# A change to a kernel

A Trainium2 kernel in raw Bass. Each change is traced through the code before it is run; then its result is given, and at the end why.

## The inputs

The reference program's inputs, by name, type and shape:

~~~text
L0_attn_x: float32 [1, 1024, 512]
L0_attn_wq_a: float32 [128, 512]
L0_attn_q_a_ln_w: float32 [128]
L0_attn_wq_b: float32 [4096, 128]
L0_attn_wkv_a: float32 [96, 512]
L0_attn_kv_a_ln_w: float32 [32]
L0_attn_wkv_b: float32 [6144, 32]
L0_attn_wo: float32 [512, 4096]
L0_ffn_gate_w: int32 [1376, 512]
L0_ffn_gate_s: float32 [1]
L0_ffn_up_w: int32 [1376, 512]
L0_ffn_up_s: float32 [1]
L0_ffn_down_w: int32 [512, 1376]
L0_ffn_down_s: float32 [1]
L0_c: float32 [1, 512]
L0_wmod: float32 [512, 3072]
~~~

## The kernel

This version passes the check below. Parts that the changes do not touch are left out, as marked.

~~~python
import concourse.bass as bass
from concourse import mybir
from concourse.alu_op_type import AluOpType as ALU
from contextlib import ExitStack
import math
import numpy as np
F32 = mybir.dt.float32
F32R = mybir.dt.float32r
BF16 = mybir.dt.bfloat16
I32 = mybir.dt.int32
ACT = mybir.ActivationFunctionType
AX = mybir.AxisListType
P = 128
S, D, H = 1024, 512, 32
R, L, HALF = 128, 32, 32
NOPE, VD = 64, 128
I = 1376
G, HG = 8, 4
KR = 2 * HALF + L
MASK_ROWS = P - KR - 1
KD = D // P
NS = S // P
QB = 512
# ... lines 24 to 28 left out
MASKED = -1e30
STEPS = [(qb, kt) for qb in range(NQB) for kt in range((qb + 1) * QB // P)]
NSTEP = len(STEPS)
ADDS = [s for s in range(NSTEP) if STEPS[s][1] > 0]
NADD = len(ADDS)
# ... lines 34 to 59 stand in the diff
def mask_rows():
# ... lines 61 to 72 stand in the diff
    m = 0.1 * math.log(128.0) + 1.0
    return (NOPE + 2 * HALF) ** -0.5 * m * m
def width(s):
    qb, kt = STEPS[s]
    return min(QB, (qb + 1) * QB - kt * P)
# ... lines 78 to 85 left out
DIAGONALS = [s for s in range(NSTEP) if first_tile(s) == STEPS[s][1]]
# ... lines 87 to 91 left out
    after = [s + 1 if s in held else s for s in range(NSTEP)]
# ... lines 93 to 100 left out
class Signals:
    def __init__(self, sem):
# ... lines 103 to 114 left out
        self.tr, self.hi, self.lo = sem("h_turned"), sem("h_high"), sem("h_low")
        self.pj, self.ss, self.rt, self.inv = sem("projected"), sem("squares"), sem("rms_roots"), sem("rms_inverse")
        self.rk, self.vr = sem("key_products"), sem("values_kept")
        self.cr, self.kr, self.t2 = sem("latents_read"), sem("key_made"), sem("latents_turned")
        self.qh, self.ql = sem("latents_high"), sem("latents_low")
# ... lines 120 to 134 stand in the diff
        self.mh, self.gt = sem("fold_high"), sem("gate_floor")
        self.ah, self.al, self.y, self.yr, self.yg = (
            sem("attn_high"), sem("attn_low"), sem("products"), sem("products_gated"), sem("residual"))
# ... lines 138 to 143 left out
        self.hh, self.hl = sem("hidden_high"), sem("hidden_low")
# ... lines 145 to 147 left out
class Memory:
    def __init__(self, nc):
        self.nc = nc
        self.at = 16512
        take = self.take
        self.ident = take("ident", [P, P])
# ... lines 154 to 167 left out
        self.Q = take("Q", [P, 2, 2, NQB, HG, QB], F32R)
# ... lines 169 to 171 left out
        rest = self.at
        self.KH = take("KH", [P, S], F32R)
        self.KL = take("KL", [P, S], F32R)
        self.V = take("V", [P, NS, L])
        late = self.at
# ... lines 177 to 180 left out
        big = self.at
        self.PR = take("PR", [P, 3, HG, QB])
        self.RD = take("RD", [P, QB])
# ... lines 184 to 191 stand in the diff
        self.WK = take("WK", [P, HG // 2, 2 * L])
        self.WF = take("WF", [P, 3 * P])
        self.WH = take("WH", [P, 3 * P], F32R)
# ... lines 195 to 211 stand in the diff
        self.WAL = take("WAL", [P, KD, ROWS], F32R)
        self.bias = take("bias", [P, ROWS], F32R)
# ... lines 214 to 216 left out
        self.lnkv = take("lnkv", [P, L])
        self.squares = take("squares", [P, 2, R + L])
        self.ms = take("ms", [P, 2, 2])
        self.rms = take("rms", [P, 2, 2])
        self.qn = take("qn", [P, 2, R])
# ... lines 222 to 227 stand in the diff
        self.hL = [low_early[:, st] for st in range(NS // 2)] + [low_late[:, st] for st in range(NS // 2)]
        self.at = queries + 4 * 2 * S * HG
        self.x = take("x_in", [P, NS, D])
        self.hH = take("hH", [P, NS, KD, P], F32R)
        assert self.at <= queries + 4 * 4 * S * HG
        self.at = late
        late_mod = [take(f"late_mod{n}", [P, KD, D]) for n in range(2)]
        assert self.at <= big
        self.at = loaded
        self.WVF = take("WV", [P, 2 * D])
        self.floor = take("floor", [P, 2, D])
        assert self.at <= folded_end
        self.at = late
        self.WI = take("WI", [P, 2, 2, KD, P], I32)
        self.DI = take("DI", [P, 2, D], I32)
        self.at = rotated
# ... lines 244 to 246 left out
        self.at = big
# ... lines 248 to 250 left out
        self.at = big
        self.DH = take("DH", [P, NCH, D], F32R)
        self.DL = take("DL", [P, NCH, D], F32R)
        self.at = rest
# ... lines 255 to 280 left out
    def take(self, name, shape, dt=F32):
        size = 2 if dt == BF16 else 4
        for n in shape[1:]:
            size *= n
        offset = self.at
        self.at += (size + 31) // 32 * 32
        assert self.at <= 229344, name
        return self.nc.alloc_sbuf_tensor_at(name, shape, dt, offset=offset)
    def hidden_part(self, hl, b):
        whole = self.Q[:, b, hl].rearrange("p f h q -> p (f h q)")
        lo = whole.shape[1] // 2 if b == 0 else 0
        return whole[:, lo:lo + NCH * P].rearrange("p (c n) -> p c n", n=P)
    def key_parts(self, b):
        return self.key[:, b].rearrange("p (n c) -> p c n", c=3)
    def slot(self, s):
        qb, kt = STEPS[s]
        return self.SUM[qb] if kt == 0 else self.PR[:, ADDS.index(s) % 2]
    def out_of(self, g, qb):
        return self.attn[:, g, qb * QB:(qb + 1) * QB]
QUERY_PLACES = [(0.10, ("w",), 0.8), (0.26, ("even", 0), 1.2),
                (0.29, ("odd", 0), 1.2), (0.34, ("lat", 0), 0.3), (0.36, ("low", 0), 0.9), (0.38, ("split", 0), 0.0),
# ... lines 302 to 319 stand in the diff
def window_table(w):
    places = []
    if w == G - 1:
        places += group_places(w, [(0.06 + 0.1 * m, ("fold", m), 1.3) for m in range(G)])
        places += group_places(w, [(0.3 + 0.3 * n, ("gate", n), 2.5) for n in range(2)])
        places += group_places(w, [(0.84 + 0.06 * st, ("high", st), 0.0) for st in range(2)])
        places += group_places(w, [(0.40 + 0.10 * d, ("mod", 2, d), 0.6) for d in range(KD)])
    else:
        places += group_places(w + 1, maxima_places(0.03, 0.76))
        if w < G - 2:
            places += group_places(w + 2, QUERY_PLACES)
# ... lines 331 to 333 left out
    places.sort(key=lambda x: x[0])
    table = []
    free = 0.0
    for n in range(NUNIT):
        place = (n + 1) / NUNIT
        for ago, s in SUMS[n]:
            if s in ADDS:
                free = max(free, place) + (HG * width(s) / 960 + 0.07) / WINDOW_US
        names = []
        while places and (n == NUNIT - 1 or max(places[0][0], free - SLACK) <= place):
            _, name, busy = places.pop(0)
            names.append(name)
            free = max(free, place) + busy / WINDOW_US
# ... lines 347 to 365 left out
FIRST_QUERIES = [[(kind, 0, hf) for kind in ("even", "odd", "lat", "low", "split")] for hf in range(2)]
FIRST_QUERIES[1].remove(("low", 0, 1))
FIRST_QUERIES[1].insert(3, ("w", 1))
MOD_STEPS = [("modstep", 0, n, k) for n in range(2) for k in range(KD)]
# ... lines 370 to 386 stand in the diff
RINGS = ((5, 6, 7), (3, 4, 5, 6, 7))
FIRST_BANK = 3
def side_turns():
    order = sum(INPUT_STEPS.values(), []) + FIRST_QUERIES[1] + FIRST_MAXIMA
# ... lines 391 to 393 left out
    order.append(("den", G - 1, 1))
    return {key: n for n, key in enumerate(key for key in order if key[0] in BANKED)}
TURN = side_turns()
DEN0 = {w: TURN[("den", w, 0)] for w in range(G)}
DEN1 = {w: TURN[("den", w, 1)] for w in range(G)}
def side_banks():
    last, banks = {}, []
    wide = {TURN[key] for key in FIRST_MAXIMA if key[0] in BANKED}
    for turn in range(len(TURN) + 2):
        bank = min(RINGS[turn in wide], key=lambda b: (last.get(b, -1), b))
        last[bank] = turn
# ... lines 405 to 407 left out
def bank_of(turn):
    return BANKS[turn]
# ... lines 410 to 415 left out
def freed(key):
    return uses(bank_of(TURN[key]), TURN[key]) + 1
def sp_program(nc, t, out, M, S_):
    sp = nc.sync
    def wait_free(engine, key):
        engine.wait_ge(S_.free[bank_of(TURN[key]) - FIRST_BANK], freed(key))
# ... lines 422 to 432 left out
    def send_queries(g, hf):
# ... lines 434 to 437 left out
        for h in range(HG):
            sp.dma_start(M.Q[0:KR, g % 2, :, hf, h, :].bitcast(F32),
                         M.TQ[h * L:(h + 1) * L, :, :, cols].bitcast(F32)).then_inc(S_.q[hf][h], 16)
    def send_first(hf, hl):
# ... lines 442 to 445 left out
        else:
            sp.wait_ge(S_.tl, hf + 1)
            wait_free(sp, ("lat", 0, hf))
        for h in range(HG):
            sp.dma_start(M.Q[0:KR, 0, hl, hf, h, :].bitcast(F32),
                         M.TQ[h * L:(h + 1) * L, :, hl, cols].bitcast(F32)).then_inc(
                             S_.q[hf][h] if hl == 0 else S_.qr[hf], 16)
    def send_maxima(g):
        wait_free(sp, ("rows", g))
# ... lines 455 to 470 stand in the diff
        sp.dma_start(M.WO[m % 2], t["wo"][m].rearrange("p (h d) -> p h d", h=HG)).then_inc(S_.wo[m % 2], 16)
    def load_gates(ch):
# ... lines 473 to 482 left out
    for st in range(NS):
        sp.dma_start(M.x[:, st, :], xt[:, st, :]).then_inc(S_.x[st], 16)
        if st == 0:
            load_columns(1)
            sp.dma_start(M.WA[:], t["wa"]).then_inc(S_.wa, 16)
            sp.dma_start(M.mask_raw[KR:P], t["mask_rows"]).then_inc(S_.mr, 16)
        if st == 2:
            sp.dma_start(M.rope_k[:], t["rope_k"]).then_inc(S_.rope, 16)
            for dst, name in ((M.lnkv, "lnkv"), (M.lnq, "lnq"), (M.ffn_s, "ffn_s")):
                sp.dma_start(dst[:], t[name]).then_inc(S_.small, 16)
# ... lines 493 to 498 left out
    send_mask_rows(0, M.KL[KR:P, :], S_.mk)
    send_mask_rows(1, M.KH[KR:P, :], S_.mk)
    for hl in range(2):
        send_mask_rows(2 + hl, M.Q[KR:P, 0, hl].rearrange("p f h q -> p (f h q)"), S_.mk)
    load_weights(1)
# ... lines 504 to 509 stand in the diff
        if w < G - 2:
            load_weights(w + 2)
# ... lines 512 to 521 stand in the diff
            for hf in range(2):
                for h in range(HG):
# ... lines 524 to 550 left out
    sp.wait_ge(S_.nd, 16 * G)
    sp.wait_ge(S_.st[0], 16 * NS // 2)
    sp.wait_ge(S_.st[1], 16 * (NS // 2 + 1))
def pe_program(nc, M, PS, S_):
    pe = nc.tensor
    def mod_rows(n, k):
        if k == 0:
            pe.wait_ge(S_.wm[4 + n], 16)
            pe.wait_ge(S_.scb, 1)
            pe.wait_ge(S_.lo, NS)
        ins = pe.matmul(PS[:, n, :], M.scb[:, k, :], M.mod_r[n][:, k, :], start=(k == 0), stop=(k == KD - 1))
        if k == KD - 1:
            ins.then_inc(S_.gp, 1)
    def shift_projected():
        pe.wait_ge(S_.wa, 16)
        pe.wait_ge(S_.tw, 1)
        for k in range(KD):
            ins = pe.matmul(PS[:, 5, 0:ROWS], M.twice[:, k, :], M.WA[:, k, :], start=(k == 0), stop=(k == KD - 1))
        ins.then_inc(S_.m, 1)
    def turn_inputs(st):
        b = st % 2
        pe.wait_ge(S_.xn, st + 1)
        if st >= 2:
            pe.wait_ge(S_.lo, st - 1)
        for d in range(KD):
            ins = pe.transpose(PS[:, b, d * P:(d + 1) * P], M.x[:, st, d * P:(d + 1) * P], M.ident[:])
        ins.then_inc(S_.tr, 1)
    def project_inputs(st):
# ... lines 579 to 583 left out
        if st == 0:
            pe.wait_ge(S_.lo, 1)
# ... lines 586 to 588 left out
        for n, (h, w) in enumerate(terms):
            if n == (2 if st == 0 else 1):
                pe.wait_ge(S_.wal, 1)
            if st > 0 and n == 2:
                pe.wait_ge(S_.lo, st + 1)
# ... lines 594 to 597 left out
        ins = pe.matmul(PS[:, 2 + b, 0:ROWS], M.oner[:], M.bias[:], start=False, stop=True)
        ins.then_inc(S_.pj, 1)
    def turn_latents(st):
# ... lines 601 to 607 left out
        pe.transpose(half[0:KR, P:2 * P], M.key[:, b, :], M.ident[:]).then_inc(S_.t2, 1)
    def side_bank(turn):
        bank = bank_of(turn)
        if uses(bank, turn) > 0:
            pe.wait_ge(S_.free[bank - FIRST_BANK], uses(bank, turn))
        return PS[:, bank, :]
    def fold_nope(g):
        bank = side_bank(TURN[("w", g)])
        pe.wait_ge(S_.w, 48 * (g + 1))
        for n in range(HG // 2):
            ins = pe.matmul(bank[:, 2 * n * L:2 * (n + 1) * L], M.WN[:, n, :], M.WK[:, n, :], start=True, stop=True)
        ins.then_inc(S_.side, 1)
    def project_queries(kind, g, hf):
        block = ("even", "odd", "lat").index(kind)
        cols = slice(hf * 512, hf * 512 + 512)
        bank = side_bank(TURN[(kind, g, hf)])
        pe.wait_ge(S_.wl, g + 1)
        if g == 0:
            pe.wait_ge(S_.ql, NS // 2 * (hf + 1))
        for k, (w, q) in enumerate(((M.WH, M.QNH), (M.WL, M.QNH), (M.WH, M.QNL))):
# ... lines 628 to 645 stand in the diff
        for h in range(HG):
            ins = pe.matmul(bank[h * L:(h + 1) * L, :], M.ones[:], M.SUM[qb][:, h, :], start=True, stop=True)
        ins.then_inc(S_.side, 1)
    def fold_values(m):
        bank = side_bank(TURN[("fold", G - 1, m)])
        pe.wait_ge(S_.wv, 16)
        pe.wait_ge(S_.wo[m % 2], 16 * (m // 2 + 1))
        for h in range(HG):
            ins = pe.matmul(bank[h * L:(h + 1) * L, :], M.WV[:, m, h, :], M.WO[m % 2][:, h, :], start=True, stop=True)
        ins.then_inc(S_.side, 1)
    def side(key):
        kind, g = key[0:2]
        if kind == "w":
            fold_nope(g)
        elif kind in ("even", "odd", "lat"):
# ... lines 661 to 674 left out
    def scores(w, s, i):
        qb, kt = STEPS[s]
        e = FIRST_EXP[s] + i // 2
        turn = NEXP * w + e
        if i % 2 == 0 and turn >= 2:
            pe.wait_ge(S_.p, turn - 1)
        ks = slice(kt * P, (kt + 1) * P)
        q0 = (first_tile(s) + i) * P - qb * QB
        qs = slice(q0, q0 + P)
        dst = PS[:, 2 * (turn % 2) + i % 2, :]
        diagonal = i == 0 and s in DIAGONALS
        if diagonal and s == 0:
# ... lines 687 to 693 stand in the diff
        if s == 0 and i == 0:
            pe.wait_ge(S_.nd, 16 * (w + 1))
        rows = P if diagonal else KR + 1
        ins = pe.matmul(dst, M.KH[0:rows, ks], M.Q[0:rows, w % 2, 1, qb, :, qs], start=False, stop=True)
        if i + 1 == EXPS[e][1] + EXPS[e][2]:
            ins.then_inc(S_.sc, 1)
    def values(w, s):
        qb, kt = STEPS[s]
        wd = width(s)
        pe.wait_ge(S_.p, NEXP * w + LAST_EXP[s] + 1)
        if kt == 0 and 2 * w + qb > 0:
            pe.wait_ge(S_.o, 2 * w + qb)
        for h in range(HG):
            ins = pe.matmul(PS[h * L:(h + 1) * L, 4, QB - wd:QB], M.V[:, kt, :], M.slot(s)[:, h, 0:wd],
                            start=(kt == 0), stop=(kt == blocks_of(qb) - 1))
        ins.then_inc(S_.pv, 1)
# ... lines 710 to 712 left out
    turn_inputs(1)
    for st in range(NS + 1):
# ... lines 715 to 721 stand in the diff
        if st > 0:
            turn_latents(st - 1)
        for key in INPUT_STEPS.get(st, ()):
            side(key)
    for key in FIRST_QUERIES[1]:
        side(key)
    pe.wait_ge(S_.cr, NS)
    for key in FIRST_MAXIMA:
        if key == ("part", 0, 0):
            keep_busy(2, 3)
        if key == ("rows", 0):
# ... lines 733 to 739 left out
    for bank in RINGS[1][:2]:
        pe.wait_ge(S_.free[bank - FIRST_BANK], uses(bank, len(TURN)))
# ... lines 742 to 751 left out
    def product_term(st, n):
# ... lines 753 to 760 left out
        for g in range(G):
            ins = pe.matmul(PS[:, out_bank(st), :], a[:, b, g, :], w[:, g, :], start=(n == 0 and g == 0),
                            stop=(n == 2 and g == G - 1))
        if n == 2:
            ins.then_inc(S_.y, 1)
    def turn_hidden(st):
# ... lines 767 to 770 left out
        for d in range(KD):
            ins = pe.transpose(PS[:, 1 + 2 * b, d * P:(d + 1) * P], M.xn2[:, b, d * P:(d + 1) * P], M.ident[:])
        ins.then_inc(S_.tr2, 1)
    for bank in RINGS[0]:
        pe.wait_ge(S_.free[bank - FIRST_BANK], uses(bank, len(TURN) - 1))
# ... lines 776 to 788 left out
    def gate_or_up(ch, hf, w):
        b, m = ch % 2, P if ch < NC else IT
        for n, (a, h) in enumerate(((M.FH, M.h2H), (M.FL, M.h2H), (M.FH, M.h2L))):
            for k in range(KD):
                ins = pe.matmul(PS[0:m, 4 * b + 2 * w + hf, :], a[b][:, w, k, 0:m],
# ... lines 794 to 797 left out
    def down(st):
# ... lines 799 to 801 left out
        for rest, chunks in ((0, range(NC)), (1, (NC,))):
# ... lines 803 to 806 left out
            for n, (a, w) in enumerate(((M.HH, M.DH), (M.HL, M.DH), (M.HH, M.DL))):
                for ch in chunks:
                    ins = pe.matmul(PS[:, 4 + b, :], a[b][0:k, ch, :], w[0:k, ch, :],
# ... lines 810 to 820 left out
    for bank in RINGS[0]:
# ... lines 822 to 838 left out
def act_program(nc, t, M, PS, S_):
# ... lines 840 to 848 left out
    def weights_modulated():
        act.wait_ge(S_.wa, 16)
        act.wait_ge(S_.mc, 1)
        for k in range(KD):
            ins = act.activation(M.WAH[:, k, :], M.WA[:, k, :], ACT.Copy, scale=M.mod_col[:, 0, k:k + 1])
        ins.then_inc(S_.wah, 1)
# ... lines 855 to 858 left out
    def h_high(st):
        act.wait_ge(S_.tr, st + 1)
        act.activation(M.hH[:, st].rearrange("p k n -> p (k n)"), PS[:, st % 2, :], ACT.Copy).then_inc(S_.hi, 1)
    def roots(st):
        b = st % 2
        bank = PS[:, 2 + b, :]
        act.wait_ge(S_.pj, st + 1)
# ... lines 866 to 873 left out
    def latents_high(st):
# ... lines 875 to 879 left out
        act.activation(M.KH[0:KR, cols], half[0:KR, P:2 * P], ACT.Copy).then_inc(S_.qh, 1)
    def weights_high(g):
        turn = TURN[("w", g)]
# ... lines 883 to 887 left out
        act.activation(M.WF[:, 0:2 * P], M.WP[:], ACT.Copy, scale=M.lnq[:]).then_inc(S_.wf, 1)
        act.wait_ge(S_.side, turn + 1)
        act.activation(M.WF[:, 2 * P:3 * P], PS[:, bank_of(turn), 0:P], ACT.Copy, scale=M.lnq[:]).then_inc(
            S_.free[bank_of(turn) - FIRST_BANK], 1)
        act.wait_ge(S_.wf, g + 1)
        act.wait_ge(S_.free[bank_of(TURN[("w", g)]) - FIRST_BANK], freed(("w", g)))
        act.activation(M.WH[:], M.WF[:], ACT.Copy).then_inc(S_.wh, 1)
    def queries_copied(kind, g, hf):
        turn = TURN[(kind, g, hf)]
        act.wait_ge(S_.side, turn + 1)
        act.wait_ge(S_.tl, 2 * g + hf - (1 if (g, hf) == (1, 0) else 0))
        act.activation(M.RT[:, ("even", "odd").index(kind), :], PS[:, bank_of(turn), :], ACT.Copy).then_inc(
            S_.free[bank_of(turn) - FIRST_BANK], 1)
    def latent_high(g, hf):
        turn = TURN[("lat", g, hf)]
        cols = slice(hf * 512, hf * 512 + 512)
        if g > 0:
            for h in range(HG):
                act.wait_ge(S_.q[hf][h], 16 * g)
        if g == 1:
# ... lines 908 to 932 stand in the diff
            for h in range(HG):
                act.wait_ge(S_.q[hf][h], 16 * g)
# ... lines 935 to 937 left out
        act.activation(M.TQ[:, 0:2, 0, cols], M.RE2 if (g, hf) == (0, 1) else M.RE, ACT.Copy).then_inc(S_.th, 1)
    def side(key):
        if key[0] == "w":
            weights_high(key[1])
        elif key[0] in ("even", "odd") and key[1] in HANDED:
            queries_copied(key[0], key[1], key[2])
        elif key[0] == "lat":
# ... lines 945 to 956 stand in the diff
        act.wait_ge(S_.no, 2 * (G - 1) + st * P // QB + 1)
        if st == 0:
            act.wait_ge(S_.side, TURN[("fold", G - 1, G - 1)] + 1)
        if st >= 2:
            act.wait_ge(S_.y, st - 1)
        act.activation(M.AH[:, st % 2], M.attn[:, :, st * P:(st + 1) * P], ACT.Copy).then_inc(S_.ah, 1)
    def exponentials(w, e):
        s, i, n = EXPS[e]
        qb, kt = STEPS[s]
        turn = NEXP * w + e
        act.wait_ge(S_.sc, turn + 1)
        if i == 0 and kt == 0:
            if w > 0:
                act.wait_ge(S_.side, (DEN0, DEN1)[qb][w - 1] + 1)
# ... lines 971 to 979 left out
    def empty(w, qb):
        act.wait_ge(S_.pv, NSTEP * w + (4 if qb == 0 else NSTEP))
        act.activation(M.out_of(w, qb), PS[:, 4, :], ACT.Copy).then_inc(S_.o, 1)
# ... lines 983 to 1003 left out
        for key in INPUT_STEPS.get(st, ()):
            side(key)
    for key in FIRST_QUERIES[1] + FIRST_MAXIMA:
# ... lines 1007 to 1022 left out
    def modulate2(st):
# ... lines 1024 to 1027 left out
        for d in range(KD):
            ins = act.activation(M.full2[:, b, d, :], PS[:, 1 + 2 * b, d * P:(d + 1) * P], ACT.Identity,
# ... lines 1030 to 1091 left out
def dve_program(nc, M, PS, S_):
# ... lines 1093 to 1108 left out
    def mod_first(n):
        dve.wait_ge(S_.silur, 1)
        dve.wait_ge(S_.wm[n], 16)
        for d in range(KD):
            ins = mod_column(n, d)
        ins.then_inc(S_.mc, 1)
    def shift_twice():
        dve.wait_ge(S_.mc, 2)
        dve.wait_ge(S_.one, 2)
        dve.tensor_copy(M.twice[:, :, 0:L + 1:L], M.mod_col[:, 1, :].unsqueeze(2).broadcast_to([P, KD, 2])).then_inc(S_.tw, 1)
# ... lines 1119 to 1121 left out
    def weights_rest():
        dve.wait_ge(S_.wah, 1)
        for k in range(KD):
            ins = dve.scalar_tensor_tensor(out=M.WAL[:, k, :], in0=M.WA[:, k, :], scalar=M.mod_col[:, 0, k:k + 1],
                                           in1=M.WAH[:, k, :].bitcast(F32), op0=ALU.mult, op1=ALU.subtract)
        ins.then_inc(S_.wal, 1)
    def shift_split():
# ... lines 1129 to 1131 left out
        low = M.bias[L:L + 1, :]
        dve.tensor_tensor(low, PS[L:L + 1, 5, 0:ROWS], low.bitcast(F32), ALU.subtract).then_inc(S_.bias, 1)
    def h_low(st):
        dve.wait_ge(S_.hi, st + 1)
        dve.tensor_tensor(M.hL[st].rearrange("p k n -> p (k n)"), PS[:, st % 2, :],
                          M.hH[:, st].rearrange("p k n -> p (k n)").bitcast(F32), ALU.subtract).then_inc(S_.lo, 1)
    def scale(st):
        b = st % 2
        bank = PS[:, 2 + b, :]
# ... lines 1141 to 1147 left out
        dve.tensor_tensor(M.rot[:, b, 1, :], bank[:, KV + L:ROWS], M.rope_k[:, st, 1, :], ALU.mult).then_inc(S_.rk, 1)
# ... lines 1149 to 1160 left out
    def even(g, hf):
        turn = TURN[("even", g, hf)]
        cols = slice(hf * 512, hf * 512 + 512)
        half = 2 * g + hf
        dve.wait_ge(S_.side, turn + 1)
# ... lines 1166 to 1169 left out
        dve.tensor_tensor(rt[:, 3, :], PS[:, bank_of(turn), :], M.sin[:, cols], ALU.mult).then_inc(S_.free[bank_of(turn) - FIRST_BANK], 1)
    def odd(g, hf):
        turn = TURN[("odd", g, hf)]
        cols = slice(hf * 512, hf * 512 + 512)
        dve.wait_ge(S_.side, turn + 1)
        rt = M.RT2 if (g, hf) == (0, 1) else M.RT
        dve.tensor_tensor(rt[:, 1, :], PS[:, bank_of(turn), :], M.sin[:, cols], ALU.mult)
        dve.tensor_tensor(rt[:, 2, :], PS[:, bank_of(turn), :], M.cos[:, cols], ALU.mult).then_inc(S_.free[bank_of(turn) - FIRST_BANK], 1)
        if (g, hf) == (0, 0):
            for kind in ("even", "odd"):
                dve.wait_ge(S_.free[bank_of(TURN[(kind, g, hf)]) - FIRST_BANK], freed((kind, g, hf)))
            dve.tensor_tensor(rt[:, 0, :], rt[:, 0, :], rt[:, 1, :], ALU.subtract).then_inc(S_.re, 1)
            dve.tensor_tensor(rt[:, 3, :], rt[:, 2, :], rt[:, 3, :], ALU.add).then_inc(S_.re, 1)
    def latent(g, hf):
        turn = TURN[("lat", g, hf)]
        cols = slice(hf * 512, hf * 512 + 512)
        dve.wait_ge(S_.lh, 2 * g + hf + 1)
# ... lines 1187 to 1211 stand in the diff
        if 2 * w + qb > 0:
            dve.wait_ge(S_.no, 2 * w + qb)
        dve.transpose(M.RD[:], PS[:, bank_of(turn), :]).then_inc(S_.free[bank_of(turn) - FIRST_BANK], 1)
    def invert(w, qb):
        half = 2 * w + qb
        dve.wait_ge(S_.free[bank_of((DEN0, DEN1)[qb][w]) - FIRST_BANK], freed(("den", w, qb)))
        dve.reciprocal(M.inverse[:], M.RD[:].rearrange("p (n l) -> p n l", l=L)[:, :, 0]).then_inc(S_.rd, 1)
        dve.wait_ge(S_.rd, 2 * half + 1)
        dve.transpose(M.RD[:].rearrange("p (n l) -> p n l", l=L),
                      M.inverse[:].unsqueeze(2).broadcast_to([P, QB // L, L])).then_inc(S_.rd, 1)
    def fold_copied(m):
        turn = TURN[("fold", G - 1, m)]
        dve.wait_ge(S_.side, turn + 1)
        if m == 0:
            dve.wait_ge(S_.sc, NEXP * (G - 1))
        dve.tensor_copy(M.MH[:, m, :], PS[:, bank_of(turn), :]).then_inc(S_.mh, 1)
        dve.wait_ge(S_.mh, m + 1)
        dve.tensor_tensor(M.ML[:, m, :], PS[:, bank_of(turn), :], M.MH[:, m, :].bitcast(F32),
                          ALU.subtract).then_inc(S_.free[bank_of(turn) - FIRST_BANK], 1)
    def floor_gate(n):
        gate = (M.gate_a, M.gate_b)[n]
        size, twice = M.floor[:, 0, :], M.floor[:, 1, :]
        dve.scalar_tensor_tensor(out=size, in0=gate[:], scalar=-1.0, in1=gate[:], op0=ALU.mult, op1=ALU.max).then_inc(S_.gt, 1)
        dve.tensor_scalar(twice, gate[:], 0.0, 2.0, ALU.is_ge, ALU.mult).then_inc(S_.gt, 1)
        dve.wait_ge(S_.gt, 4 * n + 2)
        dve.tensor_scalar(size, size, FLOOR, None, ALU.max).then_inc(S_.gt, 1)
        dve.wait_ge(S_.gt, 4 * n + 3)
        dve.scalar_tensor_tensor(out=gate[:], in0=twice, scalar=-1.0, in1=size, op0=ALU.add, op1=ALU.mult).then_inc(S_.gt, 1)
        dve.wait_ge(S_.gt, 4 * n + 4)
    def side(key):
        kind, g = key[0:2]
        if kind == "even" and g not in HANDED:
            even(g, key[2])
        elif kind == "odd" and g not in HANDED:
# ... lines 1246 to 1255 stand in the diff
            mod_late(key[2], key[3])
        elif kind == "den":
            sums_copied(g, key[2])
        elif kind == "inv":
            invert(g, key[2])
        elif kind == "fold":
            fold_copied(key[2])
        elif kind == "gate":
            floor_gate(key[2])
    def add(w, s):
        qb, kt = STEPS[s]
# ... lines 1267 to 1277 left out
    for k in range(KD):
        ins = dve.tensor_scalar(M.scb[:, k, :].rearrange("p (n l) -> p n l", l=L),
                                M.ones[:].unsqueeze(1).broadcast_to([P, P // L, L]), M.silu_c[:, k:k + 1], None, ALU.mult)
    ins.then_inc(S_.scb, 1)
# ... lines 1282 to 1314 left out
        for key in INPUT_STEPS.get(st, ()):
            side(key)
    for key in FIRST_QUERIES[1] + FIRST_MAXIMA:
# ... lines 1318 to 1393 left out
    def hidden_low(st, rest):
        b = st % 2
        dve.wait_ge(S_.hh, 2 * st + 1 + rest)
        if not rest:
            dve.tensor_tensor(M.HL[b][:, 0:NC, :], M.wide[:, :, st * P:(st + 1) * P], M.HH[b][:, 0:NC, :].bitcast(F32),
                              ALU.subtract).then_inc(S_.hl, 1)
        else:
            dve.tensor_tensor(M.HL[b][0:IT, NC, :], M.hid_rest[0:IT, st * P:(st + 1) * P],
                              M.HH[b][0:IT, NC, :].bitcast(F32), ALU.subtract).then_inc(S_.hl, 1)
# ... lines 1403 to 1430 left out
def pool_program(nc, M, S_):
    pool = nc.gpsimd
    pool.memset(M.ident[:], 0.0).then_inc(S_.const, 1)
# ... lines 1434 to 1437 left out
    pool.affine_select(out=M.ident[:], in_=M.ident[:], compare_op=ALU.not_equal, fill=1.0,
                       base=0, pattern=[[-1, P]], channel_multiplier=1).then_inc(S_.const, 1)
    pool.wait_ge(S_.const, 5)
    pool.memset(M.oner[:].bitcast(F32), 1.0).then_inc(S_.one, 1)
    pool.wait_ge(S_.one, 1)
# ... lines 1443 to 1454 stand in the diff
    def keys(st):
        b = st % 2
# ... lines 1457 to 1466 left out
    def rotate(g, hf):
        for kind in ("even", "odd"):
            pool.wait_ge(S_.free[bank_of(TURN[(kind, g, hf)]) - FIRST_BANK], freed((kind, g, hf)))
# ... lines 1470 to 1472 left out
    def rotate_even(g, hf):
        cols = slice(hf * 512, hf * 512 + 512)
        half = 2 * (g - 1) + hf
        pool.wait_ge(S_.free[bank_of(TURN[("even", g, hf)]) - FIRST_BANK], freed(("even", g, hf)))
# ... lines 1477 to 1479 left out
    def rotate_odd(g, hf):
        cols = slice(hf * 512, hf * 512 + 512)
        half = 2 * (g - 1) + hf
        pool.wait_ge(S_.free[bank_of(TURN[("odd", g, hf)]) - FIRST_BANK], freed(("odd", g, hf)))
        pool.tensor_tensor(M.RT[:, 2, :], M.RT[:, 1, :], M.cos[:, cols], ALU.mult).then_inc(S_.rp, 1)
        pool.wait_ge(S_.rp, 4 * half + 3)
        pool.tensor_tensor(M.RT[:, 1, :], M.RT[:, 1, :], M.sin[:, cols], ALU.mult).then_inc(S_.rp, 1)
    def rotated_sum(g, hf):
# ... lines 1488 to 1499 stand in the diff
            pool.wait_ge(S_.free[bank_of(TURN[("lat", g, hf)]) - FIRST_BANK], freed(("lat", g, hf)))
        pool.wait_ge(S_.th, 2 * g + hf + 1)
# ... lines 1502 to 1506 left out
        pool.tensor_tensor(M.out_of(w, qb), M.out_of(w, qb), M.RD[:], ALU.mult).then_inc(S_.no, 1)
    def side(key):
# ... lines 1509 to 1516 stand in the diff
            rotate_odd(g, key[2])
        elif kind == "sum":
            rotated_sum(g, key[2])
        elif kind == "odd" and (g, key[2]) != (0, 0):
            rotate(g, key[2])
        elif kind == "rest" or kind == "split" and (g, key[2]) != (0, 0):
            split_low(g, key[2])
        elif kind == "norm":
# ... lines 1525 to 1530 left out
        for key in INPUT_STEPS.get(st, ()):
            side(key)
    for key in FIRST_QUERIES[1] + FIRST_MAXIMA:
# ... lines 1534 to 1560 left out
def build(nc, t, out):
    with ExitStack() as top:
        S_ = Signals(lambda name: top.enter_context(nc.semaphore(name)))
        PS = top.enter_context(nc.psum_tensor("PS", [P, 8, 512], F32))
        M = Memory(nc)
# ... lines 1566 to 1571 left out
def rotary_tables():
    dim, base, factor, orig = 2 * HALF, 10000.0, 128.0, 1024
    def corr(r):
        return dim * math.log(orig / (r * 2 * math.pi)) / (2 * math.log(base))
    low, high = max(math.floor(corr(32.0)), 0), min(math.ceil(corr(1.0)), dim - 1)
    hi = high + 0.001 if low == high else float(high)
    ramp = np.clip((np.arange(dim // 2, dtype=np.float32) - low) / (hi - low), 0.0, 1.0)
    keep = 1.0 - ramp
# ... lines 1580 to 1632 left out
~~~

## The check

Each version is built for the chip and then run in the instruction-level simulator with its race detector on. The run must end, and the outputs must be finite and agree with the reference within bounds. A version can fail by a data race, a semaphore race, a deadlock, NaN or inf, wrong values, a read of memory that it has not written, or a refusal by the build. The simulator fills memory that was never written with NaN and refuses most reads of bytes that still belong to an earlier tile.

## Change 1, to the kernel above

~~~diff
--- before.py
+++ after.py
@@ -34,26 +34,12 @@
 ROWS = R + KR + 2 * HALF
 KV = R + 2 * HALF
 COLUMN_PARTS, ROW_PARTS = [1, 0, 4, 3], [2, 5]
-def maxima_parts():
-    earlier = []
-    for qt in (3, 2, 1, 4, 5, 6, 7):
-        for lo in range(0, qt * P, 512):
-            w = min(512, qt * P - lo)
-            n = 512 // w
-            earlier += [(qt, lo, w, h, n) for h in range(0, HG, n)]
-    parts = []
-    for k, part in enumerate(earlier):
-        parts.append(part)
-        qt = len(parts) - 1 - k
-        if qt < NS and k >= 2 + qt * (len(earlier) - 5) / NS:
-            parts.append((qt, qt * P, P, 0, HG))
-    return parts
-PARTS = maxima_parts()
+PARTS = [(qt, kt) for qt in range(NS) for kt in range(qt + 1)]
 HANDED = (1,)
 def is_diagonal(k):
-    return PARTS[k][1] == PARTS[k][0] * P
+    return PARTS[k][0] == PARTS[k][1]
 def mask_levels():
-    sizes = [2] * (MASK_ROWS * 2 - 3) + [3] * 3
+    sizes = [4] * (MASK_ROWS - 3) + [5] * 3
     starts = [sum(sizes[:n]) for n in range(len(sizes))]
     assert sum(sizes) == P - 1
     return list(zip(starts, sizes))
@@ -61,12 +47,17 @@
     k = np.zeros((2, L, P), np.float32)
     q = np.zeros((2, L, P), np.float32)
     for n, (start, size) in enumerate(mask_levels()):
-        hide, keep = (30, 45) if size == 2 else (20, 32)
-        row = (n // MASK_ROWS, 1 + n % MASK_ROWS)
+        hide, keep, near = (20, 32, 4) if size == 4 else (16, 23, 0)
+        row, at = 1 + n, 0
         for i in range(size):
-            q[row + (start + i,)] = -2.0 ** (hide - i * (hide + keep))
-            k[row + (start + 1 + i,)] = 2.0 ** (i * (hide + keep))
-        k[row + (slice(start + size + 1, P),)] = 2.0 ** ((size - 1) * (hide + keep))
+            if i > 0:
+                at += hide + (keep if i % 2 == 0 else near)
+            q[0, row, start + i] = -2.0 ** (hide - at)
+            if i % 2 == 0:
+                q[1, row, start + i] = -2.0 ** (hide - at)
+            else:
+                k[0, row, start + 1 + i:] = 2.0 ** at
+            k[1, row, start + 1 + i:] = 2.0 ** at
     k[1, 0] = 1.0
     return np.concatenate([k, q]).transpose(1, 0, 2)
 def softmax_scale():
@@ -120,15 +111,15 @@
         self.wf, self.wh, self.wl = sem("w_folded"), sem("w_high"), sem("w_low")
         self.side, self.free = sem("side_filled"), [sem(f"bank{b}_free") for b in RINGS[1]]
         self.rp = sem("rotary_products")
-        self.ds, self.dm = sem("diagonal_masked"), sem("diagonal_reduced")
         self.re, self.th, self.lh, self.tl = sem("rotated"), sem("rot_high"), sem("latent_high"), sem("rot_low")
         self.q = [[sem(f"q_half{hf}_sent{h}") for h in range(HG)] for hf in range(2)]
         self.qr = [sem("first_rests0_sent"), sem("first_rests1_sent")]
-        self.nj, self.nm, self.nd = sem("halves_joined"), sem("maxima_joined"), sem("maxima_sent")
+        self.nm, self.nd = sem("maxima_joined"), sem("maxima_sent")
         self.gp, self.gcp = sem("gate_products"), sem("gates_copied")
         self.mask = sem("more_constants")
         self.mr, self.mm, self.mk, self.mq = (
-            sem("mask_rows_loaded"), sem("mask_rows_made"), sem("mask_rows_even_sent"), sem("mask_rows_odd_sent"))
+            sem("mask_rows_loaded"), sem("mask_rows_made"), sem("mask_rows_even_sent"),
+            [sem("mask_rows_odd_high_sent"), sem("mask_rows_odd_low_sent")])
         self.sc, self.p, self.pv = sem("scores"), sem("weights"), sem("values")
         self.ad = sem("added")
         self.o, self.rd, self.no = sem("values_copied"), sem("sums_inverted"), sem("values_normal")
@@ -184,8 +175,7 @@
         self.inverse = take("inverse", [P, QB // L])
         rotated = self.at
         self.RT = take("RT", [P, 4, 512])
-        made = self.at
-        self.diag = take("diag", [P, 2, HG, P])
+        self.MX = take("MX", [P, NS, 2, HG, NS // 2, P // L])
         loaded = self.at
         self.WP = take("WP", [P, 2 * P])
         self.WN = take("WN", [P, HG // 2, R])
@@ -195,17 +185,10 @@
         self.WL = take("WL", [P, 3 * P], F32R)
         self.at = max(self.at, loaded + 4 * 4 * D)
         folded_end = self.at
-        self.NM = take("NM", [HG * NS, P], F32R)
+        self.NM = take("NM", [P, L], F32R)
         self.identb = take("identb", [P, P], BF16)
         self.c_rows = take("c_rows", [P, D])
-        self.NMa = take("NMa", [P, 2, HG, NS // 2])
-        self.NMb = take("NMb", [P, HG, NS // 2])
-        self.NMd = take("NMd", [P, 2, HG, NS // 2])
-        self.NMj = take("NMj", [P, 2, HG, NS // 2])
-        self.at = made
-        self.mask_raw = take("mask_raw", [P, 2 * 2, P])
-        self.mask_made = take("mask_made", [P, 2 * 2, P], F32R)
-        assert self.at <= loaded
+        self.NMj = take("NMj", [P, 2, HG, NS // 2, P // L])
         self.at = wide
         self.WA = take("WA", [P, KD, ROWS])
         self.WAH = take("WAH", [P, KD, ROWS], F32R)
@@ -222,6 +205,8 @@
         self.rot = take("rot", [P, 2, 2, 2 * HALF])
         self.key = take("key", [P, 2, KR])
         low_early = take("low_early", [P, NS // 2, KD, P], F32R)
+        self.mask_raw = take("mask_raw", [P, 2 * 2, P])
+        self.mask_made = take("mask_made", [P, 2 * 2, P], F32R)
         assert self.at <= rest
         self.at = big + 4 * 2 * HG * QB
         low_late = take("low_late", [P, NS // 2, KD, P], F32R)
@@ -302,18 +287,9 @@
                 (0.47, ("even", 1), 1.2), (0.50, ("odd", 1), 1.2), (0.55, ("lat", 1), 0.3), (0.57, ("low", 1), 0.9), (0.60, ("split", 1), 0.0)]
 WINDOW_US = 57.0
 SLACK = 0.04
-LEAST_BEHIND = 3
 def maxima_places(begin, end):
-    cost = [0.35 if is_diagonal(k) else 0.14 + PARTS[k][2] * PARTS[k][4] / 960 for k in range(len(PARTS))]
-    diagonals = [k for k in range(len(PARTS)) if is_diagonal(k)]
-    at = lambda k: begin + (end - begin) * sum(cost[:k]) / sum(cost)
-    places = []
-    for k in range(len(PARTS)):
-        for qt, d in enumerate(diagonals):
-            if k == min(d + LEAST_BEHIND + 1, (diagonals + [len(PARTS)] * 2)[qt + 2]):
-                places.append((at(k), ("least", qt), 0.65))
-        places.append((at(k), ("part", k), 0.0 if is_diagonal(k) else cost[k]))
-    return places + [(end + 0.02, ("join",), 0.1), (end + 0.12, ("rows",), 0.3)]
+    places = [(begin + (end - begin) * k / len(PARTS), ("part", k), 0.7) for k in range(len(PARTS))]
+    return places + [(end + 0.02, ("join",), 1.2), (end + 0.12, ("rows",), 0.3)]
 def group_places(g, places):
     return [(place, (name[0], g) + name[1:], 0.0 if name[0] in ("even", "odd") and g in HANDED else busy)
             for place, name, busy in places]
@@ -370,17 +346,15 @@
 INPUT_STEPS = {2: FIRST_FOLDS, NS - 3: FIRST_QUERIES[0][0:2], NS - 2: FIRST_QUERIES[0][2:5],
                NS - 1: [("rest", 0, 0)] + MOD_STEPS[0:1], NS: MOD_STEPS[1:2]}
 FIRST_MAXIMA = MOD_STEPS[2:3]
-MOD_PIECES = dict(zip((5, 10, 14, 18, 21), ([step] for step in MOD_STEPS[3:])))
-MOD_PIECES.update({7: [("modrow", 0, 0)], 26: [("modrow", 0, 1)]})
+MOD_PIECES = dict(zip((6, 12, 17, 21, 25), ([step] for step in MOD_STEPS[3:])))
+MOD_PIECES.update({8: [("modrow", 0, 0)], 30: [("modrow", 0, 1)]})
 LOW_PIECES = {0: [("low", 0, 1)], 14: [("low", 1, 0)], len(PARTS) - 1: [("lat", 1, 1)]}
-HANDED_PIECES = {0: [("even", 1, 0)], 1: [("odd", 1, 0)], 2: [("lat", 1, 0), ("sum", 1, 0)], 3: [("split", 1, 0)],
-                 5: [("even", 1, 1)], 6: [("odd", 1, 1)], 7: [("sum", 1, 1)]}
+HANDED_PIECES = {3: [("even", 1, 0)], 7: [("odd", 1, 0)], 11: [("lat", 1, 0), ("sum", 1, 0)], 14: [("split", 1, 0)],
+                 22: [("even", 1, 1)], 26: [("odd", 1, 1)], 29: [("sum", 1, 1)]}
 for key in [key for _, key, _ in sorted(group_places(0, maxima_places(0.0, 0.9)), key=lambda x: x[0])]:
     FIRST_MAXIMA.append(key)
-    if key[0] == "part" and is_diagonal(key[2]):
-        FIRST_MAXIMA += HANDED_PIECES.get(PARTS[key[2]][0], [])
     if key[0] == "part":
-        FIRST_MAXIMA += MOD_PIECES.get(key[2], []) + LOW_PIECES.get(key[2], [])
+        FIRST_MAXIMA += HANDED_PIECES.get(key[2], []) + MOD_PIECES.get(key[2], []) + LOW_PIECES.get(key[2], [])
 FIRST_MAXIMA.insert(FIRST_MAXIMA.index(("join", 0)) + 1, ("low", 1, 1))
 FIRST_MAXIMA.append(("split", 1, 1))
 BANKED = ("w", "even", "odd", "lat", "part", "rows", "den", "fold")
@@ -455,16 +429,16 @@
         if g == 0:
             sp.wait_ge(S_.mk, 64)
         if g == 1:
-            sp.wait_ge(S_.mq, 32)
-        sp.dma_start(M.Q[KR:KR + 1, g % 2, 1].rearrange("p f h (n q) -> p (f h n) q", q=P).bitcast(F32),
+            sp.wait_ge(S_.mq[1], 16)
+        sp.dma_start(M.Q[KR:KR + 1, g % 2, 1].rearrange("p f h (n q) -> p (f h n) q", q=L).bitcast(F32),
                      M.NM[:].bitcast(F32)).then_inc(S_.nd, 16)
     def send_mask_rows(kind, dst, done):
         n = dst.shape[1] // P
         sp.dma_start(dst.rearrange("p (n q) -> p n q", q=P).bitcast(F32),
                      M.mask_made[KR:P, kind, :].bitcast(F32).unsqueeze(1).broadcast_to([P - KR, n, P])).then_inc(done, 16)
-    def copy_mask_rows(hl, done):
+    def copy_mask_rows(hl):
         sp.dma_start(M.Q[KR:P, 1, hl].rearrange("p f h q -> p (f h q)").bitcast(F32),
-                     M.Q[KR:P, 0, hl].rearrange("p f h q -> p (f h q)").bitcast(F32)).then_inc(done, 16)
+                     M.Q[KR:P, 0, hl].rearrange("p f h q -> p (f h q)").bitcast(F32)).then_inc(S_.mq[hl], 16)
     def load_wo(m):
         if m >= 2:
             sp.wait_ge(S_.side, TURN[("fold", G - 1, m - 2)] + 1)
@@ -504,6 +478,9 @@
     for hf in range(2):
         for hl in range(2):
             send_first(hf, hl)
+    sp.wait_ge(S_.pj, NS)
+    sp.wait_ge(S_.mk, 64)
+    copy_mask_rows(0)
     send_queries(1, 0)
     send_maxima(0)
     for w in range(G):
@@ -512,10 +489,8 @@
         if w < G - 1:
             send_queries(w + 1, 1)
         if w == 0:
-            sp.wait_ge(S_.pj, NS)
             sp.wait_ge(S_.nd, 16)
-            for hl in range(2):
-                copy_mask_rows(hl, S_.mq)
+            copy_mask_rows(1)
         if w < G - 2:
             send_queries(w + 2, 0)
         if w == G - 2:
@@ -628,18 +603,22 @@
             ins = pe.matmul(bank, w[:, block * P:(block + 1) * P], q[:, cols], start=(k == 0), stop=(k == 2))
         ins.then_inc(S_.side, 1)
     def maxima_part(g, k):
-        qt, lo, w, h0, n = PARTS[k]
+        qt, kt = PARTS[k]
+        f, rows = qt // 4, P if is_diagonal(k) else KR
         bank = side_bank(TURN[("part", g, k)])
-        qs = slice(qt % 4 * P, qt % 4 * P + P)
-        for i in range(n):
-            pe.wait_ge(S_.q[qt // 4][h0 + i], 16 * (g + 1))
-            ins = pe.matmul(bank[:, i * w:(i + 1) * w], M.Q[0:KR, g % 2, 0, qt // 4, h0 + i, qs],
-                            M.KH[0:KR, lo:lo + w], start=(i == 0), stop=(i == n - 1))
-        ins.then_inc(S_.side, 1)
+        if kt == 0 and qt % 4 == 0:
+            for h in range(HG):
+                pe.wait_ge(S_.q[f][h], 16 * (g + 1))
+        if k == 0 and g == 0:
+            pe.wait_ge(S_.mk, 64)
+        if k == 0 and g == 1:
+            pe.wait_ge(S_.mq[0], 16)
+        pe.matmul(bank, M.KH[0:rows, kt * P:(kt + 1) * P], M.Q[0:rows, g % 2, 0, f, :, qt % 4 * P:(qt % 4 + 1) * P],
+                  start=True, stop=True).then_inc(S_.side, 1)
     def maxima_rows(g):
         bank = side_bank(TURN[("rows", g)])
-        pe.wait_ge(S_.nm, g + 1)
-        pe.transpose(bank[0:HG * NS, 0:P], M.NMj[:].rearrange("p f h n -> p (f h n)"), M.ident[:]).then_inc(S_.side, 1)
+        pe.wait_ge(S_.nm, 2 * g + 2)
+        pe.transpose(bank[:, 0:P], M.NMj[:].rearrange("p f h n s -> p (f h n s)"), M.ident[:]).then_inc(S_.side, 1)
     def denominator(w, qb):
         bank = side_bank((DEN0, DEN1)[qb][w])
         pe.wait_ge(S_.ad, NADD * w + (3 if qb == 0 else NADD))
@@ -687,7 +666,8 @@
             if w == 0:
                 pe.wait_ge(S_.mk, 64)
             if w == 1:
-                pe.wait_ge(S_.mq, 32)
+                for hl in range(2):
+                    pe.wait_ge(S_.mq[hl], 16)
         pe.matmul(dst, M.KH[0:KR, ks], M.Q[0:KR, w % 2, 0, qb, :, qs], start=True, stop=False)
         rows = P if diagonal else KR
         pe.matmul(dst, M.KL[0:rows, ks], M.Q[0:rows, w % 2, 0, qb, :, qs], start=False, stop=False)
@@ -715,7 +695,7 @@
         if st < NS:
             project_inputs(st)
         if st == 0:
-            pe.wait_ge(S_.mask, 4)
+            pe.wait_ge(S_.mask, 3)
             keep_busy(7, 3)
         if st + 2 < NS:
             turn_inputs(st + 2)
@@ -908,25 +888,9 @@
             act.wait_ge(S_.qr[hf], 16 * HG)
         act.wait_ge(S_.side, turn + 1)
         act.activation(M.TQ[:, 2, 0, cols], PS[:, bank_of(turn), :], ACT.Copy).then_inc(S_.lh, 1)
-    def rows_copied(g):
-        turn = TURN[("rows", g)]
-        act.wait_ge(S_.side, turn + 1)
-        if g > 0:
-            act.wait_ge(S_.nd, 16 * g)
-        act.activation(M.NM[:], PS[0:HG * NS, bank_of(turn), 0:P], ACT.Copy).then_inc(S_.free[bank_of(turn) - FIRST_BANK], 1)
     def gate_copied(key):
         act.wait_ge(S_.gp, key[2] + 1)
         act.activation((M.gate_a, M.gate_b)[key[2]][:], PS[:, key[2], :], ACT.Copy).then_inc(S_.gcp, 1)
-    def diagonal_copied(g, k):
-        qt = PARTS[k][0]
-        turn = TURN[("part", g, k)]
-        if g == 0 and qt < 2:
-            act.wait_ge(S_.mk, 64)
-        if NS * g + qt >= 2:
-            act.wait_ge(S_.dm, NS * g + qt - 1)
-        act.wait_ge(S_.side, turn + 1)
-        act.activation(M.diag[:, qt % 2].rearrange("p h k -> p (h k)"), PS[:, bank_of(turn), :], ACT.Copy).then_inc(
-            S_.free[bank_of(turn) - FIRST_BANK], 1)
     def split_high(g, hf):
         cols = slice(hf * 512, hf * 512 + 512)
         if g > 0:
@@ -945,12 +909,8 @@
             latent_high(key[1], key[2])
         elif key[0] == "modrow":
             gate_copied(key)
-        elif key[0] == "rows":
-            rows_copied(key[1])
         elif key[0] == "split":
             split_high(key[1], key[2])
-        elif key[0] == "part" and is_diagonal(key[2]):
-            diagonal_copied(key[1], key[2])
         elif key[0] == "high":
             attn_high(key[2])
     def attn_high(st):
@@ -1187,25 +1147,30 @@
         dve.tensor_tensor(M.TQ[:, 2, 1, cols], PS[:, bank_of(turn), :], M.TQ[:, 2, 0, cols].bitcast(F32),
                           ALU.subtract).then_inc(S_.free[bank_of(turn) - FIRST_BANK], 1)
     def part_reduced(g, k):
-        qt, lo, w, h0, n = PARTS[k]
+        qt, kt = PARTS[k]
         turn = TURN[("part", g, k)]
-        dst = M.NMb[:, h0:h0 + n, qt % 4] if lo > 0 else M.NMa[:, qt // 4, h0:h0 + n, qt % 4]
+        if k == 0 and g == 0:
+            dve.wait_ge(S_.mask, 2)
         dve.wait_ge(S_.side, turn + 1)
-        dve.tensor_reduce(dst, PS[:, bank_of(turn), 0:n * w].rearrange("p (h k) -> p h k", k=w), axis=AX.X, op=ALU.max,
-                          negate=True).then_inc(S_.free[bank_of(turn) - FIRST_BANK], 1)
-    def diagonal_reduced(g, qt):
-        dve.wait_ge(S_.ds, NS * g + qt + 1)
-        dve.tensor_reduce(M.NMd[:, qt // 4, :, qt % 4], M.diag[:, qt % 2], axis=AX.X, op=ALU.max,
-                          negate=True).then_inc(S_.dm, 1)
+        dve.tensor_reduce(M.MX[:, kt, qt // 4, :, qt % 4, :],
+                          PS[:, bank_of(turn), :].rearrange("p (h s q) -> p h s q", h=HG, q=L), axis=AX.X, op=ALU.max,
+                          apply_transpose=True).then_inc(S_.free[bank_of(turn) - FIRST_BANK], 1)
     def join(g):
-        for k in (len(PARTS) - 3, len(PARTS) - 2, len(PARTS) - 1):
-            dve.wait_ge(S_.free[bank_of(TURN[("part", g, k)]) - FIRST_BANK], freed(("part", g, k)))
-        dve.tensor_tensor(M.NMa[:, 1], M.NMa[:, 1], M.NMb[:], ALU.min).then_inc(S_.nj, 1)
-        dve.wait_ge(S_.nj, g + 1)
-        dve.wait_ge(S_.dm, NS * (g + 1))
+        last = ("part", g, len(PARTS) - 1)
+        dve.wait_ge(S_.free[bank_of(TURN[last]) - FIRST_BANK], freed(last))
         if g > 0:
             dve.wait_ge(S_.side, TURN[("rows", g - 1)] + 1)
-        dve.tensor_tensor(M.NMj[:], M.NMa[:], M.NMd[:], ALU.min).then_inc(S_.nm, 1)
+        for f in range(2):
+            dve.tensor_reduce(M.NMj[:, f].rearrange("p h n s -> p (h n s)"),
+                              M.MX[:, 0:NS // 2 * (f + 1), f].rearrange("p k h n s -> p (h n s) k"), axis=AX.X,
+                              op=ALU.max).then_inc(S_.nm, 1)
+    def rows_reduced(g):
+        turn = TURN[("rows", g)]
+        dve.wait_ge(S_.side, turn + 1)
+        if g > 0:
+            dve.wait_ge(S_.nd, 16 * g)
+        dve.tensor_reduce(M.NM[:], PS[:, bank_of(turn), 0:P].rearrange("p (k q) -> p q k", q=L), axis=AX.X, op=ALU.max,
+                          negate=True).then_inc(S_.free[bank_of(turn) - FIRST_BANK], 1)
     def sums_copied(w, qb):
         turn = (DEN0, DEN1)[qb][w]
         dve.wait_ge(S_.side, turn + 1)
@@ -1246,10 +1211,10 @@
             odd(g, key[2])
         elif kind == "low":
             latent(g, key[2])
-        elif kind == "part" and not is_diagonal(key[2]):
+        elif kind == "part":
             part_reduced(g, key[2])
-        elif kind == "least":
-            diagonal_reduced(g, key[2])
+        elif kind == "rows":
+            rows_reduced(g)
         elif kind == "join":
             join(g)
         elif kind == "mod":
@@ -1443,12 +1408,11 @@
     pool.memset(M.twice[:], 0.0).then_inc(S_.one, 1)
     pool.wait_ge(S_.one, 2)
     pool.memset(M.identb[:], 0.0).then_inc(S_.mask, 1)
-    pool.memset(M.NMa[:], -MASKED).then_inc(S_.mask, 1)
-    pool.memset(M.NMb[:], -MASKED).then_inc(S_.mask, 1)
+    pool.memset(M.MX[:], MASKED).then_inc(S_.mask, 1)
     pool.wait_ge(S_.mask, 1)
     pool.affine_select(out=M.identb[:], in_=M.identb[:], compare_op=ALU.not_equal, fill=1.0, base=0,
                        pattern=[[-1, P]], channel_multiplier=1).then_inc(S_.mask, 1)
-    pool.wait_ge(S_.mask, 4)
+    pool.wait_ge(S_.mask, 3)
     pool.wait_ge(S_.mr, 16)
     pool.tensor_copy(M.mask_made[KR:P], M.mask_raw[KR:P]).then_inc(S_.mm, 1)
     pool.wait_ge(S_.mm, 1)
@@ -1488,12 +1452,6 @@
         pool.wait_ge(S_.rp, 4 * (2 * (g - 1) + hf) + 4)
         pool.tensor_tensor(M.RT[:, 0, :], M.RT[:, 0, :], M.RT[:, 1, :], ALU.subtract).then_inc(S_.re, 1)
         pool.tensor_tensor(M.RT[:, 3, :], M.RT[:, 2, :], M.RT[:, 3, :], ALU.add).then_inc(S_.re, 1)
-    def diagonal(g, k):
-        qt = PARTS[k][0]
-        tile = M.diag[:, qt % 2]
-        pool.wait_ge(S_.free[bank_of(TURN[("part", g, k)]) - FIRST_BANK], freed(("part", g, k)))
-        pool.affine_select(out=tile, in_=tile, compare_op=ALU.is_ge, fill=MASKED, base=0, pattern=[[0, HG], [-1, P]],
-                           channel_multiplier=1).then_inc(S_.ds, 1)
     def split_low(g, hf):
         cols = slice(hf * 512, hf * 512 + 512)
         if (g, hf) != (0, 1):
@@ -1509,8 +1467,6 @@
         kind, g = key[0:2]
         if kind == "w":
             weights_low(g)
-        elif kind == "part" and is_diagonal(key[2]):
-            diagonal(g, key[2])
         elif kind == "even" and g in HANDED:
             rotate_even(g, key[2])
         elif kind == "odd" and g in HANDED:
~~~

### Trace

1. Hunks in order.
- PARTS becomes 36 (qt, kt) tiles, and `is_diagonal` is qt == kt.
- `mask_levels` and `mask_rows` get 4- and 5-query levels.
- Semaphores `ds`, `dm`, `nj` go; `mq` becomes a pair.
- `diag` becomes `MX`. `NM` and `NMj` are reshaped, `NMa`, `NMb`, `NMd` go, and the mask tiles move behind `low_early`.
- "least" places go, and the piece tables get new indices.
- SP: `send_maxima` uses q=L, and `copy_mask_rows(0)` is issued earlier.
- PE: parts put keys on partitions, the row transpose is 128 wide, and the waits on `mq` and `mask` change.
- ACT loses the row and diagonal copies; DVE gains a transposed reduce, a two-part join and `rows_reduced`.
- Pool memsets `MX` and loses `diagonal`.

2. Level count: MASK_ROWS = 128 - 96 - 1 = 31. 28 fours and 3 fives give 112 + 15 = 127 = P - 1, so the assertion holds. `row = 1 + n` ends at 31, inside L = 32.

3. Does the mask hide exactly the later keys? Kinds 0 and 1 go to KL and KH, kinds 2 and 3 to Q high and Q low.
- Size 4: `at` is 0, 24, 76, 100. q[0] is -2^20, -2^-4, -2^-56, -2^-80; k[1] steps 1, 2^24, 2^76, 2^100.
- Scores add k[0]·q[0] (KL with Q high) and k[1]·q[1] (KH with Q low). Query 1: q[1] is 0 and k[0] is 0 at key start+1, so nothing is added; key start+2 gets -2^20. Query 2: kept keys get at most about -2^-31, key start+3 gets -2^20. Query 3: kept keys about -2^-56, key start+4 -2^20.
- Size 5: `at` is 0, 16, 55, 71, 110. Query 4's last kept key gets about -2^-23, and its first hidden key -2^16. The largest size is 2^16·2^110 = 2^126 plus 2^87, which is finite.

4. Does the maxima product, KH with Q high, tolerate this? Query 1 of a four sees -2^-4 on its own key, and a five sees -1. That lowers an estimated maximum by at most 1. The same offset feeds both the numerator and the sum, so it cancels. Hidden keys get -2^16 or lower. Row KR of KH is 1, but `q[0,0]` is 0, so nothing leaks from there.

5. Maxima shapes. The stationary operand is KH [rows, 128] and the moving one is Q [rows, 4, 128], 512 columns, one bank, as PSUM allows. Out is keys by (h, query). `apply_transpose` over "p (h s q)" with q = 32 turns 32×32 blocks, the size the Trainium skill gives for a VectorE transpose. Partition 32·kb + q then holds the maximum over the 32 keys of block kb. Out is [P,4,4], which matches `M.MX[:, kt, qt // 4, :, qt % 4, :]`. The Trainium skill does not say how the reduce combines with the transpose.

6. Is every MX byte that is read written? `join` reads k = 0..3 for f = 0 and 0..7 for f = 1. Tiles with kt > qt are never written by a part; `pool.memset(M.MX[:], MASKED)` covers them. Pool's `mask` increments are identb 1, MX 2, select 3. The DVE waits for 2 before its first part, and PE for 3. The GPSIMD text has an instruction complete only when all eight cores are done, and cores take instructions in order, so 2 cannot precede MX. In later groups the same tiles are rewritten and the others keep -1e30.

7. The join waits only for the last part. All parts are now reduced on the DVE, whose queue is strict FIFO, so the last part's increment of `free` covers the others. Input "(h n s) k" is [P,64,4] or [P,64,8] and out is 64 each. Two `nm` increments per group match `2 * g + 2`. NMj reuse waits on `side` past the previous rows turn.

8. Rows. The transpose gives (f h n s) on 128 partitions by 128 columns. `rows_reduced` views "(k q) -> q k", maximum over the 4 key blocks, negated, into NM [128,32]. The SP destination splits 4096 elements as 128 by 32, (f h n) with n = 16 being (n s), the same order. NM reuse waits for `nd >= 16 * g`. The removed ACT copy had incremented `free` once, and the DVE now does.

9. The F32R output of that reduce: the op is a maximum, which accumulates nothing, and other DVE lines write F32R. No printed builder line refuses it.

10. Mask copies. `copy_mask_rows(0)` now writes Q[KR:P,1,0] after `pj >= NS` and `mk >= 64`. Q[:,1] starts 32768 bytes past `queries`, where x (16384 bytes) sits. PE transposes x before the projections that raise `pj`, so those reads are over. Group 1's part 0 waits `mq[0] >= 16`. The low copy still follows `nd >= 16`, so it carries group 0's maxima row, which `send_maxima(1)` overwrites after `mq[1] >= 16`. Scores of w = 1 wait for both. Each `mq` has one increment, so no mixing.

11. Query waits: qt = 0 waits for half 0 of all four heads, qt = 4 for half 1; the tiles between follow on PE. Group 0 waits `mk` at k = 0 before using mask rows.

12. Space. MX is 1024 floats, 4096 bytes, just as diag was. NM falls from 512 to 128 bytes, NMj grows to 512, the three others go. The moved mask tiles add 4096 bytes before `assert self.at <= rest`. The printed tensors from WA on sum to about 31.5 KB, but where `wide` lies and lines 214 to 216 are left out, so this limit, and what else once used those bytes, cannot be settled. The move is needed, since MX is memset where the mask tiles were.

13. Could the new order lock? Handed pieces stand at 3, 7, 11, 14, 22, 26, 29, all below 36. lat(1,0) at 11 is freed by low(1,0) at 14. ACT's even(1,1) at 22 needs `tl >= 3`, which Pool's split at 14 gives once that low is done. After part 35 comes lat(1,1), then join, low(1,1), rows: the DVE's join waits on no later PE work. Modulation steps 3 to 7 precede their modrows at 8 and 30. No cycle appears.

14. Leftover names: `ds`, `dm`, `nj`, `NMa`, `NMb`, `NMd` and `diag` vanish with every printed user.

15. Weighing: no certain fault was met. The riskiest new access is the transposed reduce into MX read by `join`; `pool.memset(M.MX[:], MASKED)` with `dve.wait_ge(S_.mask, 2)` and the wait on `freed(last)` close it. Remaining doubts are the unseen layout around the moved mask tiles and acceptance of the transposed reduce by the build. The forecast is a pass.

Verdict before the run: it passes the check (chance of passing: 76 in 100).

### Result

The version passed the check. It also gave the right result on a Trainium2 chip.

## Why change 1 passed

A near version deadlocked:

~~~text
DeadlockException: Deadlock detected!
simulate(): machine quiescent with 43 timeline(s) still parked — deadlock:
  core 0 I-1610: parked on SemWait { wait: SyncWait { sync_type: semaphore, id: 162, ant_name: Some("bank6_free"), wait_mode: sem_ge_imm, wait_value: Some(6), wait_reg: None }, receive_overhead_ns: 8 }
  core 0 I-187: parked on SemWait { wait: SyncWait { sync_type: semaphore, id: 168, ant_name: Some("rot_low"), wait_mode: sem_ge_imm, wait_value: Some(3), wait_reg: None }, receive_overhead_ns: 0 }
[cut]
~~~

From that version to this one:

~~~diff
--- before.py
+++ after.py
@@ -349,5 +349,5 @@
 MOD_PIECES = dict(zip((6, 12, 17, 21, 25), ([step] for step in MOD_STEPS[3:])))
 MOD_PIECES.update({8: [("modrow", 0, 0)], 30: [("modrow", 0, 1)]})
-LOW_PIECES = {0: [("low", 0, 1)], 16: [("low", 1, 0)], len(PARTS) - 1: [("lat", 1, 1)]}
+LOW_PIECES = {0: [("low", 0, 1)], 14: [("low", 1, 0)], len(PARTS) - 1: [("lat", 1, 1)]}
 HANDED_PIECES = {3: [("even", 1, 0)], 7: [("odd", 1, 0)], 11: [("lat", 1, 0), ("sum", 1, 0)], 14: [("split", 1, 0)],
                  22: [("even", 1, 1)], 26: [("odd", 1, 1)], 29: [("sum", 1, 1)]}
~~~

The place most easily broken is the position of `("low", 1, 0)` among the maxima parts. `lat(1,0)` stands after part 11 and takes a side bank. That bank is freed only by the DVE's `latent`, which `low` calls.

During `FIRST_MAXIMA` the ring is `(3, 4, 5, 6, 7)`, and `min(RINGS[turn in wide], key=...)` picks the least recently used of these five banks. The next banked turns are parts 12, 13, 14, 15 and 16, so part 16 takes the bank of `lat(1,0)`. In `side_bank` the PE waits there for that bank's `free`.

With `16: [("low", 1, 0)]` the DVE, in list order, must reduce part 16 before `low(1,0)`. Part 16 waits for `low`, and `low` stands behind part 16. The message shows a wait on `bank6_free` for 6. It also shows `rot_low` for 3. ACT's `even(1,1)` waits for 2·1 + 1 = 3, but only after a `side` that the PE, stopped at part 16, never gives, so the parked wait stands in lines left out. It fits the cycle too: Pool's `split_low(1,0)` waits for the same free.

With `14: [("low", 1, 0)]` the DVE frees the bank after part 14, two parts before it is needed. The rule comes from the code: within `FIRST_MAXIMA`, where the ring has five banks, the consumer that frees a bank must come before the fifth later banked turn in its engine's list. The message fits the cycle; with that one line changed, the version here passed in the simulator and on the chip.

The trace in hindsight. The forecast was right. Step 13 decided it: it named the tie of `lat(1,0)` to `low(1,0)` at 14 and the need for `tl >= 3`. It did not count the five banks, so "No cycle appears" was true but lacked the reason why 14 holds and 16 does not.

Step 3 is false in one number: "Query 4's last kept key gets about -2^-23". Two products of -2^-23 each are added there, so it is -2^-22, still harmless.

The result settles step 5's and step 9's doubts over the transposed reduce and the F32R output, and step 12's limit for the moved mask tiles. Step 12 rested on left-out lines, as it said.

To carry over. When work is re-interleaved over a ring of PSUM banks, count the banked turns between the filling of a bank and its next use, and check that the freeing consumer stands earlier in its own engine's list than the work of that next turn.
